# A change to a kernel

A Trainium2 kernel in raw Bass. Each change is traced through the code before it is run; then its result is given, and at the end why.

## The inputs

From the reference program:

~~~python
kernel_name = 'mk_flamingo_gated_d1_seqx_r4_a3a7af'
~~~

The reference program's inputs, by name, type and shape:

~~~text
x: float32 [16, 256, 256]
ctx_1024: float32 [16, 256, 256]
g_xattn: float32 [1]
g_ffn: float32 [1]
L0_xattn_wq: float32 [256, 256]
L0_xattn_wk: float32 [256, 256]
L0_xattn_wv: float32 [256, 256]
L0_ffn_Wg: float32 [8, 256]
L0_ffn_W1: float32 [8, 704, 256]
L0_ffn_W2: float32 [8, 704, 256]
L0_ffn_W3: float32 [8, 256, 704]
~~~

## The kernel

This version passes the check below. Parts that the changes do not touch are left out, as marked.

~~~python
from contextlib import ExitStack
import numpy as np
import concourse.bass as bass
from concourse import mybir
ALU = mybir.AluOpType
ACT = mybir.ActivationFunctionType
F32 = mybir.dt.float32
BF16 = mybir.dt.bfloat16
F16 = mybir.dt.float16
I32 = mybir.dt.int32
U32 = mybir.dt.uint32
AX_X = mybir.AxisListType.X
P = 128
EPS = 1e-5
# ... lines 15 to 21 stand in the diff
    T = B * S
    KD = D // P
    KT = S // P
    NT = T // P
    KF = H // P
    HL = H - KF * P
    KH = KF + 1
    KM = 2 * KF + 1
# ... lines 30 to 33 left out
    ROW = D + 16
    W_AT, ID_AT = D, D + E
    RING = 10
    REGION = T + P
    MOE_TILES = (TOP_K * T + E * (P - 1)) // P
    BANK = 512
    ARENA = 6656
    COUNTED = 8
    COUNT_STEP = 13
    ROWS = 3
# ... lines 44 to 49 left out
    AT_STEP = {2: 0, 3: 1, 5: 2, 6: 3, 8: 4, 9: 5, 11: 6, 12: 7, 14: 8, 15: 9}
    AT_PAIR = {0: 10, 1: 11, 2: 12, 3: 13, 4: 14, 5: 15}
    IN_STEPS = len(AT_STEP)
    STEP_OF = {m: n for n, m in AT_STEP.items()}
# ... lines 54 to 56 left out
    assert EARLY * N2 <= TOP_K * S * COUNTED - E * (N2 - 1) and len(AT_PAIR) + 2 <= EARLY
    assert 2 * LATE >= 2 * LATE_PAIRS + SINGLES + E - 1 and PAIRS == 4 * EARLY and EARLY == 8
    PARTS = [(0, 0), (1, 0), (0, 1)]
# ... lines 60 to 65 stand in the diff
    W2_v = W2T.rearrange("(c p) (e h) -> p c e h", p=P, e=E)
    W3_v = W3T[0:KF * P].rearrange("(k p) e d -> p k e d", p=P)
    W3_w = W3T[KF * P:H]
    xs = nc.dram_tensor("rows_by_expert", (E * REGION, ROW), F32, kind="Internal").ap()
    with ExitStack() as ctx:
        def sb(name, shape, dt=F32):
            return ctx.enter_context(nc.sbuf_tensor(name, shape, dt))
        def sem(name):
            return ctx.enter_context(nc.semaphore(name))
        psum = ctx.enter_context(nc.psum_tensor("psum", [P, 8, BANK], F32))
        bank = [psum[:, i, :] for i in range(8)]
        arena = ctx.enter_context(nc.sbuf_tensor("arena", [P, ARENA], F32))
        def carve(at, shape, rows=P):
            n = int(np.prod(shape))
            assert at + n <= ARENA
            names = " ".join("abcd"[:len(shape)])
            flat = arena[0:rows, at:at + n]
            if len(shape) == 1:
                return flat
            return flat.rearrange(f"p ({names}) -> p {names}", **dict(zip("abcd", shape)))
# ... lines 86 to 90 left out
        halves = sb("halves", [P, 3, E], I32)
        w_scale = sb("w_scale", [P, 2], I32)
# ... lines 93 to 101 stand in the diff
        ones_f = sb("ones_f", [P, P])
        before = sb("before", [P, P], BF16)
# ... lines 104 to 107 left out
        token = sb("token", [P, NT], I32)
# ... lines 109 to 114 left out
        xa = sb("xa", [P, RING * KT, D])
        xn2r = sb("xn2r", [P, ROWS, KT, ROW])
        xn2f = carve(0, [KT, D])
        ctx_s = carve(1024, [2, KD, S])
        stats = sb("stats", [P, 2, KT, 6])
        mv1 = sb("mv1", [P, 2, KT, 2])
        mv2 = sb("mv2", [P, 2, KT, 2])
        var_eps = sb("var_eps", [P, 2, 2 * KT])
# ... lines 123 to 138 stand in the diff
        mask = sb("mask", [P, KT, E], BF16)
        seen = sb("seen", [P, 2, 2, E], BF16)
# ... lines 141 to 145 left out
        left = sb("left", [1, E], I32)
# ... lines 147 to 158 left out
        def x_at(m):
            return KT * (m % RING)
# ... lines 161 to 191 left out
        s_const = sem("s_const")
# ... lines 193 to 195 left out
        s_w = sem("s_w")
# ... lines 197 to 199 left out
        s_qk_copied = sem("s_qk_copied")
# ... lines 201 to 204 left out
        s_half = sem("s_half")
        s_scale = sem("s_scale")
        s_hi12 = sem("s_hi12")
# ... lines 208 to 218 stand in the diff
        s_x = [sem(f"s_x_{k}") for k in range(RING)]
        s_ctx = [sem(f"s_ctx{k}") for k in range(2)]
        s_st1 = sem("s_st1")
        s_st2 = sem("s_st2")
        s_mv1 = sem("s_mv1")
        s_mv2 = sem("s_mv2")
# ... lines 225 to 232 stand in the diff
        s_v_copied = sem("s_v_copied")
        s_sc = sem("s_sc")
        s_raw = sem("s_raw")
        s_max = sem("s_max")
        s_exp = sem("s_exp")
        s_pt = sem("s_pt")
        s_pt_copied = sem("s_pt_copied")
# ... lines 240 to 248 stand in the diff
        s_hot = sem("s_hot")
        s_mask = sem("s_mask")
        s_seen1 = sem("s_seen1")
        s_seen = sem("s_seen")
        s_rank = sem("s_rank")
        s_place = sem("s_place")
# ... lines 255 to 257 left out
        s_cnt = sem("s_cnt")
        s_plan = sem("s_plan")
# ... lines 260 to 269 left out
        s_u = sem("s_u")
        s_silu = sem("s_silu")
# ... lines 272 to 274 left out
        s_y = sem("s_y")
        s_y_copied = sem("s_y_copied")
# ... lines 277 to 294 stand in the diff
        ul_ps = flat_ps[HL:P, KF * N2:KH * N2]
        u_ps = flat_ps[:, KH * N2:KM * N2]
        g1_ps = psum[:, 0:2, 0:HB]
        u1_ps = psum[:, 2:4, 0:HB]
# ... lines 299 to 305 stand in the diff
            if pair(i):
                return [(2 * i + h, i, 2 * k4 + h) for h in range(2)]
# ... lines 308 to 312 left out
        def at_least(eng, s, v):
            if v > 0:
                eng.wait_ge(s, v)
        def live(m):
            return 0 <= m < B
        def half_of(m):
# ... lines 319 to 326 stand in the diff
                expert[u] = eng.snap(held[UNROLL - n + u], min_val=0, max_val=E - 1)
        def over_slots(eng, step, take=lambda i, n: None):
# ... lines 329 to 336 left out
        def _(sp):
            def load_x(m):
                if m >= RING:
                    sp.wait_ge(s_xn2, m - RING + 1)
                    sp.wait_ge(s_x2st[m % 2], 16 * ((m - RING) // 2 + 1))
                sp.dma_start(xa[:, x_at(m):x_at(m) + KT, :], x_v[m]).then_inc(s_x[m % RING], 16)
# ... lines 343 to 348 stand in the diff
                    sp.dma_start(w12_in[:, 0], W1_v[:, :, m // 2, :]).then_inc(s_w12[0], 16)
                else:
                    sp.dma_start(w12_in[:, 1, :, 0:HL], W2_v[:, :, m // 2, HM:H]).then_inc(s_w12[1], 16)
                    sp.dma_start(w12_in[:, 1, :, HL:H], W2_v[:, :, m // 2, 0:HM]).then_inc(s_w12[1], 16)
            def load_w3(e):
                at_least(sp, s_lo3, e)
                sp.dma_start(w3_in[:, 0:KF, :], W3_v[:, :, e, :]).then_inc(s_w3, 16)
                for half in range(2):
                    sp.dma_start(w3_in[half * HL:(half + 1) * HL, KF, :], W3_w[:, e, :]).then_inc(s_w3, 16)
# ... lines 358 to 383 stand in the diff
            sp.wait_ge(s_map, 1)
            for k in range(2):
                sp.wait_ge(s_scat[k], 16 * KT * TOP_K * ((COUNTED + 1 - k) // 2))
                sp.wait_ge(s_x2st[k], 16 * 4)
            pad_at = [sp.alloc_register(f"pad_at_{e}") for e in range(E)]
            def pads():
                sp.wait_ge(s_pad_at, 1)
                sp.load(pad_at, pad_i[0:1, :])
                for e in range(E):
                    at = sp.snap(pad_at[e], min_val=e * REGION, max_val=e * REGION + T)
                    sp.dma_start(xs[bass.ds(at, P), :], zrow[:]).then_inc(s_pad, 16)
            def all_rows():
                for k in range(2):
                    sp.wait_ge(s_scat[k], 16 * KT * TOP_K * (B // 2))
                sp.wait_ge(s_pad, 16 * E)
                sp.wait_ge(s_map, 2)
# ... lines 400 to 416 left out
        def _(pool):
# ... lines 418 to 474 left out
            def low_rows(m):
                r = m % ROWS
                pool.wait_ge(s_xf, m + 1)
                pool.wait_ge(s_xh, m + 1)
                pool.tensor_copy(xn2r[:, r, :, ID_AT].bitcast(I32), token[:, KT * m:KT * m + KT])
                pool.tensor_tensor(xn2r[:, r, :, D // 2:D].bitcast(F16), xn2f,
                                   xn2r[:, r, :, 0:D // 2].bitcast(F16), ALU.subtract).then_inc(s_xn2, 1)
# ... lines 482 to 490 left out
            def add_rows(i, h):
# ... lines 492 to 497 left out
                pool.indirect_dma_start(
                    out=out[:, :], out_offset=bass.IndirectOffsetOnAxis(ap=id_s[:, t8:t8 + 1], axis=0),
                    in_=y_s[:, t8 % 4, :], in_offset=None, compute_op=ALU.add).then_inc(s_add[t % 2], 16)
            for i in range(SLOTS + 1):
# ... lines 502 to 505 left out
                if i == 1:
                    for k in range(2):
                        pool.wait_ge(s_x2st[k], 16 * (B // 2))
                if i >= 2 and pair(i - 2):
                    add_rows(i - 2, 1)
                if i - 1 in AT_PAIR:
# ... lines 512 to 519 stand in the diff
            act.activation(qk[:], z_ps, ACT.Copy).then_inc(s_qk_copied, 1)
            def gates_of_branches():
                act.wait_ge(s_gate, 32)
                act.activation(tanh_g[:], gates[:], ACT.Tanh).then_inc(s_tanh, 1)
# ... lines 524 to 530 stand in the diff
                for t in range(KT):
# ... lines 532 to 540 stand in the diff
                act.dma_start(out_v[m], xa[:, x_at(m):x_at(m) + KT, :]).then_inc(s_x2st[m % 2], 16)
            def exponents(m):
# ... lines 543 to 547 left out
                ins.then_inc(s_exp, 1)
# ... lines 549 to 562 left out
            def copy_turned(i, k):
                n = N2 if pair(i) else P
                act.wait_ge(s_xt, i + 1)
                act.activation(xg_t[:, k, :, :, 0:n], xt_ps[:, :, :, 0:n], ACT.Copy).then_inc(s_xgt, 1)
            for n in range(-1, B):
                k, e = n % 2, n // 2
                if n == 0:
# ... lines 570 to 580 stand in the diff
                    norm_rows(AT_STEP[n])
                if live(n - 2):
# ... lines 583 to 585 left out
                if live(n):
                    act.wait_ge(s_scale, n + 1)
# ... lines 588 to 596 stand in the diff
                    squares(n + 1)
            held = [act.alloc_register(f"expert_{u}") for u in range(UNROLL)]
            expert = {}
            def gate(i, u):
                act.wait_ge(s_g, i + 1)
                at_least(act, s_hmul, i)
                if pair(i):
                    act.activation(act_g[HL:P, KF * N2:KH * N2], gl_ps, ACT.Silu,
                                   scale=w_unscale[0:HL, 0, bass.ds(expert[u], 1)].bitcast(F32))
                    act.activation(act_g[:, 0:KF * N2], g_ps, ACT.Silu,
                                   scale=w_unscale[:, 0, bass.ds(expert[u], 1)].bitcast(F32)).then_inc(s_silu, 1)
                else:
                    act.activation(act_g[:, 0:H].rearrange("p (b h) -> p b h", b=2), g1_ps, ACT.Silu,
                                   scale=w_unscale[:, 0, bass.ds(expert[u], 1)].bitcast(F32)).then_inc(s_silu, 1)
# ... lines 611 to 617 left out
            def copy_product(i, k4, h):
# ... lines 619 to 623 left out
                act.activation(y_s[:, t8 % 4, :], y_ps[t8 % 2], ACT.Copy, scale=wsum[:, t8:t8 + 1]).then_inc(s_y_copied, 1)
            def moe_step(i, j, k4, u, on):
# ... lines 626 to 634 left out
                if on(i - 2) and pair(i - 2):
# ... lines 636 to 642 stand in the diff
                    high(i, k)
                if at == 0:
                    store_rows(B - 2)
# ... lines 646 to 653 left out
        def _(pe):
# ... lines 655 to 661 left out
            pe.wait_ge(s_const, CONSTS)
            def turn(dst, src, rows, cols, ident=ident):
                for c in range(cols):
# ... lines 665 to 672 stand in the diff
                return ins
# ... lines 674 to 683 stand in the diff
            def values(m):
# ... lines 685 to 707 stand in the diff
            def turn_gathered(i, j, k):
                pe.wait_ge(s_row[k], landed(i, j))
                for half in range(2 if pair(i) else 1):
                    for h in range(2):
                        for c in range(KD):
                            at = h * (D // 2) + c * (P // 2)
                            ins = pe.transpose(xt_ps[:, h, c, half * P:(half + 1) * P],
                                               xg[:, k, half, at:at + P // 2].bitcast(F16), ident16[:])
# ... lines 716 to 773 stand in the diff
                    for q, w_part in enumerate((0, 1)):
                        for c in range(KD):
                            for x_part in range(2 - w_part):
                                ins = pe.matmul(flat_ps[:, j * N2:(j + 1) * N2], w12[w_part][:, c, bass.ds(e * (2 * H) + j * P, P)],
                                                xg_t[:, k, x_part, c, :], start=(q == 0 and c == 0 and x_part == 0),
                                                stop=(q == 1 and c == KD - 1))
                return ins
# ... lines 781 to 807 left out
            expert = {}
# ... lines 809 to 815 left out
            def moe_step(i, j, k4, u, on):
                k = k4 % 2
                at = i
                if on(i):
# ... lines 820 to 822 left out
                    at_least(pe, s_h5, i if pair(i) else PAIRS)
                    pe.wait_ge(s_xgt, i + 1)
# ... lines 825 to 830 stand in the diff
                            pe.wait_ge(s_lo12, 2 * E)
                            to_hidden(range(KF, KH), expert[u], k).then_inc(s_g, 1)
                            values(B - 1)
                        else:
                            to_hidden(range(KH), expert[u], k).then_inc(s_g, 1)
                    else:
                        to_hidden_rows(g1_ps[:, 0, 0:HL], HM, HL, expert[u], k)
                        to_hidden_rows(g1_ps[:, 0, HL:HB], 0, HB - HL, expert[u], k)
# ... lines 839 to 880 stand in the diff
                dve.tensor_scalar(scale_at, half_exp, -float(ONE), 203.0 * ONE, ALU.mult, ALU.add).then_inc(s_s, 1)
            def unscale(dst, half_exp, less):
                return dve.tensor_scalar(dst, half_exp, float(ONE), float((51 - less) * ONE), ALU.mult, ALU.add)
            def centre_router():
                dve.wait_ge(s_wg_sum, 1)
# ... lines 886 to 888 left out
                ins.then_inc(s_wg, 1)
# ... lines 890 to 922 left out
            def high_rows(m):
                k = m % 2
                h = half_of(m)
                dve.wait_ge(s_rstd, rstd_made(m))
                dve.scalar_tensor_tensor(out=shift[:, k, :], in0=mv2[:, k, :, 0], scalar=-1.0, in1=rstd[:, h, 0:KT],
                                         op0=ALU.mult, op1=ALU.mult).then_inc(s_shift, 1)
                if m >= ROWS:
                    dve.wait_ge(s_scat[(m - ROWS) % 2], 16 * KT * TOP_K * ((m - ROWS) // 2 + 1))
                for t in range(KT):
# ... lines 932 to 937 stand in the diff
                dve.tensor_tensor(place[:], rank_ps.rearrange("p (t e) -> p t e", t=KT),
                                  region_of[:].unsqueeze(1).to_broadcast([P, KT, E]), ALU.add).then_inc(s_place, 1)
                dve.wait_ge(s_place, m + 1)
                dve.tensor_tensor(placed[:], hot[:], place[:].unsqueeze(2).to_broadcast([P, KT, TOP_K, E]),
                                  ALU.mult).then_inc(s_placed, 1)
                dve.wait_ge(s_placed, m + 1)
                at_least(dve, s_scat[k], 16 * KT * TOP_K * (m // 2))
                with nc.allow_low_precision(reason="whole numbers below 2 ** 24"):
                    dve.tensor_reduce(slot_i[:, k, :], placed[:].rearrange("p t c e -> p (t c) e"), AX_X,
                                      ALU.add).then_inc(s_slot, 1)
# ... lines 948 to 953 stand in the diff
            def residual(m):
# ... lines 955 to 964 stand in the diff
                dve.wait_ge(s_x2, m + 1)
                at_least(dve, s_mv2, m)
# ... lines 967 to 971 left out
                    ins = dve.bn_aggr(mv2[:, m % 2, t, :], stats[:, 1, t, :])
# ... lines 973 to 985 stand in the diff
                                  iota_e[:].unsqueeze(1).unsqueeze(1).to_broadcast([P, KT, TOP_K, E]),
                                  ALU.is_equal).then_inc(s_hot, 1)
                dve.wait_ge(s_hot, m + 1)
                at_least(dve, s_rank, m)
                dve.tensor_tensor(mask[:], hot[:, :, 0, :], hot[:, :, 1, :], ALU.add).then_inc(s_mask, 1)
                dve.wait_ge(s_mask, m + 1)
                at_least(dve, s_seen, m)
# ... lines 993 to 999 stand in the diff
                dve.tensor_tensor(seen[:, 1 - k, 0, :], seen[:, k, 1, :], mask[:, 1, :], ALU.add).then_inc(s_seen, 1)
            def units():
                dve.wait_ge(s_half, B)
# ... lines 1003 to 1008 left out
                dve.scalar_tensor_tensor(out=unscale_y[:], in0=unscale_y[:], scalar=tanh_g[:, 1:2], in1=h_unit[:, 1, :].bitcast(F32),
                                         op0=ALU.mult, op1=ALU.mult).then_inc(s_unit, 1)
            plan = [0]
            def link(ins):
                plan[0] += 1
                ins.then_inc(s_plan, 1)
                dve.wait_ge(s_plan, plan[0])
            def full_pairs():
                plan[0] += 1
                dve.wait_ge(s_plan, plan[0])
                link(dve.tensor_scalar(ntile[:], cnt_i[:], N2.bit_length() - 1, None, ALU.logical_shift_right))
                dve.tensor_scalar(begin[:, 0:E], ntile[:], -float(N2), float(REGION), ALU.mult, ALU.add)
                link(dve.tensor_tensor(early_upto, upto[0:1], ntile[:].unsqueeze(1).to_broadcast([1, E, E]), ALU.mult))
                link(dve.tensor_reduce(ends[:, 0:E], early_upto, AX_X, ALU.add))
                link(dve.tensor_tensor(early_past, ends[:, 0:E].unsqueeze(1).to_broadcast([1, EARLY, E]),
                                       iota_t[:, 0:EARLY].unsqueeze(2).to_broadcast([1, EARLY, E]), ALU.is_le))
                dve.tensor_tensor(early_gaps, early_past, begin[:, 0:E].unsqueeze(1).to_broadcast([1, EARLY, E]), ALU.mult)
                link(dve.tensor_reduce(early_e, early_past, AX_X, ALU.add))
                dve.tensor_copy(e_i[:, 0:EARLY], early_e)
                link(dve.tensor_reduce(early_row, early_gaps, AX_X, ALU.add))
                link(dve.scalar_tensor_tensor(out=early_row, in0=iota_t[:, 0:EARLY], scalar=float(N2), in1=early_row,
                                              op0=ALU.mult, op1=ALU.add))
                early_rows = row_i[:, 0:2 * EARLY].rearrange("p (n h) -> p n h", h=2)
                dve.tensor_copy(early_rows[:, :, 0], early_row)
                dve.tensor_scalar(early_rows[:, :, 1], early_row, float(P), None, ALU.add).then_inc(s_map, 1)
                link(dve.tensor_tensor(done[:], ends[:, 0:E], ntile[:], ALU.subtract))
                dve.tensor_scalar(done[:], done[:], float(EARLY), None, ALU.min)
                link(dve.tensor_scalar(ends[:, 0:E], ends[:, 0:E], float(EARLY), None, ALU.min))
                link(dve.tensor_tensor(done[:], ends[:, 0:E], done[:], ALU.subtract))
# ... lines 1038 to 1049 left out
            def other_slots():
# ... lines 1051 to 1078 left out
                dve.tensor_scalar(row_i[:, 2 * PAIRS:MOE_TILES], late_row[:, LATE_PAIRS:LATE], begin[:, 0:1], pad_f[:, E - 1:E],
                                  ALU.add, ALU.min)
# ... lines 1081 to 1089 stand in the diff
                if n + 1 in AT_STEP and AT_STEP[n + 1] < n - 1:
                    second_moments(AT_STEP[n + 1])
# ... lines 1092 to 1097 left out
                if n == COUNT_STEP:
                    dve.wait_ge(s_cnt, 1)
                    dve.tensor_scalar(cnt_i[:], cnt_ps[0:1], 0.0, None, ALU.add).then_inc(s_plan, 1)
# ... lines 1101 to 1109 left out
                    lo12(n)
                if live(n - 1):
# ... lines 1112 to 1123 stand in the diff
            expert = {}
            def weights_and_rows(i, j, k4, e):
# ... lines 1126 to 1130 left out
                dve.tensor_scalar(wsum[:, at:at + n].unsqueeze(2), meta[:, k, 0:n, bass.ds(e, 1)], unscale_y[:, bass.ds(e, 1)], None,
                                  ALU.mult).then_inc(s_wsum, 1)
# ... lines 1133 to 1135 left out
                dve.tensor_copy(id_s[:, at:at + n].unsqueeze(2), meta[:, k, 0:n, E:E + 1].bitcast(I32)).then_inc(s_id, 1)
            def mixed(i, e):
                dve.wait_ge(s_silu, i + 1)
# ... lines 1139 to 1141 left out
            def combined(i, e):
                dve.wait_ge(s_u, i + 1)
                if pair(i):
                    dve.scalar_tensor_tensor(out=hid[:, 0:KF * N2], in0=u_ps, scalar=h_unit[:, 0, bass.ds(e, 1)].bitcast(F32),
                                             in1=act_g[:, 0:KF * N2], op0=ALU.mult, op1=ALU.mult).then_inc(s_hmul, 1)
                else:
                    dve.wait_ge(s_silu, i + 1)
# ... lines 1149 to 1151 left out
                    dve.scalar_tensor_tensor(out=hid[:, HL:HL + H].rearrange("p (b h) -> p b h", b=2), in0=u1_ps,
                                             scalar=h_unit[:, 0, bass.ds(e, 1)].bitcast(F32),
                                             in1=act_g[:, 0:H].rearrange("p (b h) -> p b h", b=2),
                                             op0=ALU.mult, op1=ALU.mult).then_inc(s_hmul, 1)
            def low(i, k):
# ... lines 1157 to 1159 left out
                dve.tensor_tensor(hid_p[k][0:HL, KF * n:KH * n], full[HL:P, KF * n:KH * n], hid_p[k][HL:P, KF * n:KH * n], ALU.subtract)
                dve.tensor_tensor(hid_p[k][:, KH * n:KM * n], full[:, 0:KF * n], hid_p[k][:, 0:KF * n], ALU.subtract).then_inc(s_lo, 1)
# ... lines 1162 to 1190 stand in the diff
def kernel(x, ctx_1024, g_xattn, g_ffn, L0_xattn_wq, L0_xattn_wk, L0_xattn_wv, L0_ffn_Wg, L0_ffn_W1, L0_ffn_W2, L0_ffn_W3):
    import concourse.bacc as bacc
    from concourse.bass_utils import run_bass_kernel_spmd
# ... lines 1194 to 1205 stand in the diff
        "W3T": np.transpose(L0_ffn_W3, (2, 0, 1)),
    }
# ... lines 1208 to 1217 left out
~~~

## The check

Each version is built for the chip and then run in the instruction-level simulator with its race detector on. The run must end, and the outputs must be finite and agree with the reference within bounds. A version can fail by a data race, a semaphore race, a deadlock, NaN or inf, wrong values, a read of memory that it has not written, or a refusal by the build. The simulator fills memory that was never written with NaN and refuses most reads of bytes that still belong to an earlier tile.

## Change 1, to the kernel above

~~~diff
--- before.py
+++ after.py
@@ -15,7 +15,7 @@
 TOP_K = 2
 ONE = 1 << 23
 XN_EXP = 11
-def gated_cross_attention_and_experts(nc, x, ctxT, g_xattn, g_ffn, wqT, wkT, wv, WgT, W1T, W2T, W3T, out):
+def gated_cross_attention_and_experts(nc, x, xT, ctxT, g_xattn, g_ffn, wqT, wkT, wv, wvT, WgT, W1T, W2T, W3T, out):
     B, S, D = x.shape
     E = WgT.shape[1]
     H = W3T.shape[0]
@@ -60,6 +60,7 @@
     CONSTS = 2
     UNROLL = 8
     x_v = x.rearrange("b (t p) d -> b p t d", p=P)
+    xT_v = xT.rearrange("b (c p) s -> b p c s", p=P)
     ctx_v = ctxT.rearrange("b (c p) s -> b p c s", p=P)
     out_v = out[0:T].rearrange("(b t p) d -> b p t d", p=P, t=KT)
     W1_v = W1T.rearrange("(c p) (e h) -> p c e h", p=P, e=E)
@@ -93,9 +94,9 @@
         w_unscale = sb("w_unscale", [P, 3, E], I32)
         wq_t = carve(5120, [KD, D])
         wk_t = carve(5632, [KD, D])
-        wv_s = sb("wv_s", [P, KD, D])
+        wv_s = sb("wv_s", [P, KD, D + E])
+        wv_t = carve(0, [KD, D])
         wg_s = sb("wg_s", [P, KD, E])
-        wg_c = sb("wg_c", [P, KD, E])
         qk = sb("qk", [P, KD, D])
         ident = sb("ident", [P, P])
         ident16 = sb("ident16", [P, P], F16)
@@ -123,16 +124,18 @@
         rstd = sb("rstd", [P, 2, 2 * KT])
         shift = sb("shift", [P, 2, KT])
         wq_mean = sb("wq_mean", [P, KD])
-        x_t = carve(3072, [KD, S])
-        z_s = carve(3584, [KD, S])
-        v_s = carve(4096, [2, KT, D])
+        x_t = [carve(3072, [KD, S]), carve(2304, [KD, S])]
+        z_s = carve(3584, [KD, S + E])
+        wg_c = z_s[:, :, S:S + E]
+        v_s = carve(4112, [2, KT, D + E])
         nmax = sb("nmax", [P, KT])
         nbias = sb("nbias", [P, 2, KT])
-        probs = carve(5120, [KT, S])
+        probs = carve(5168, [KT, S])
         sums = sb("sums", [P, 2, KT])
         rsum = sb("rsum", [P, KT])
-        probs_t = carve(5632, [KT, S])
-        x2_t = carve(6144, [KD, S])
+        probs_t = carve(5680, [KT, S])
+        logits = carve(6192, [B, KT, E])
+        x_logits = carve(6448, [2, KT, E])
         top8 = sb("top8", [P, KT, 8])
         idx8 = sb("idx8", [P, KT, 8], U32)
         hot = sb("hot", [P, KT, TOP_K, E])
@@ -208,11 +211,16 @@
         s_hi3 = sem("s_hi3")
         s_lo12 = sem("s_lo12")
         s_lo3 = sem("s_lo3")
+        s_wg_in = sem("s_wg_in")
         s_wg_sum = sem("s_wg_sum")
+        s_wvg = sem("s_wvg")
+        s_wvg_copied = sem("s_wvg_copied")
+        s_xw = sem("s_xw")
         s_wg = sem("s_wg")
         s_pool = sem("s_pool")
         s_x2st = [sem(f"s_x2st{k}") for k in range(2)]
         s_xf = sem("s_xf")
+        s_xt_in = [sem(f"s_xt_in{k}") for k in range(2)]
         s_xh = sem("s_xh")
         s_shift = sem("s_shift")
         s_dummy = sem("s_dummy")
@@ -225,8 +233,6 @@
         s_ve = sem("s_ve")
         s_rstd = sem("s_rstd")
         s_xn2 = sem("s_xn2")
-        s_t1 = sem("s_t1")
-        s_t1_copied = sem("s_t1_copied")
         s_z = sem("s_z")
         s_z_copied = sem("s_z_copied")
         s_v = sem("s_v")
@@ -240,9 +246,6 @@
         s_rsum = sem("s_rsum")
         s_pv = sem("s_pv")
         s_x2 = sem("s_x2")
-        s_t2 = sem("s_t2")
-        s_t2_copied = sem("s_t2_copied")
-        s_rt = sem("s_rt")
         s_rcopy = sem("s_rcopy")
         s_top = sem("s_top")
         s_idx = sem("s_idx")
@@ -277,18 +280,19 @@
         s_wsum = sem("s_wsum")
         s_id = sem("s_id")
         s_add = [sem(f"s_add{k}") for k in range(2)]
-        t1_ps = bank[0].rearrange("p (c s) -> p c s", c=KD)
+        pt_ps = bank[0].rearrange("p (t s) -> p t s", t=KT)
         z_ps = bank[1].rearrange("p (c s) -> p c s", c=KD)
-        v_ps = bank[2].rearrange("p (t d) -> p t d", t=KT)
-        sc_ps = bank[3].rearrange("p (t s) -> p t s", t=KT)
-        pt_ps = bank[4].rearrange("p (t s) -> p t s", t=KT)
-        o_ps = bank[5].rearrange("p (t d) -> p t d", t=KT)
-        t2_ps = bank[6].rearrange("p (c s) -> p c s", c=KD)
-        rt_ps = bank[7][:, 0:KT * E]
-        rank_ps = bank[7][:, 64:64 + KT * E]
-        cnt_ps = bank[7][:, 128:128 + E]
-        ssq_ps = bank[7][:, 192:194]
+        v_ps = psum[:, 2:4, 0:D + E]
+        sc_ps = psum[:, 4:6, 0:S]
+        xw_ps = psum[:, 4:6, S:S + E]
+        sc_and_xw_ps = psum[:, 4:6, 0:S + E]
+        last_pt_ps = bank[5].rearrange("p (t s) -> p t s", t=KT)
+        o_ps = psum[:, 6:8, 0:D + E]
+        rank_ps = bank[7][:, 320:320 + KT * E]
+        cnt_ps = bank[7][:, 384:384 + E]
+        ssq_ps = bank[7][:, 448:450]
         wg_sum_ps = bank[6][:, 0:E]
+        wvg_ps = bank[0][:, 0:KD * E].rearrange("p (c e) -> p c e", c=KD)
         flat_ps = psum[:].rearrange("p a b -> p (a b)")
         g_ps = flat_ps[:, 0:KF * N2]
         gl_ps = flat_ps[0:HL, KF * N2:KH * N2]
@@ -299,7 +303,6 @@
         ht_ps = flat_ps[:, 4 * BANK:4 * BANK + KH * P]
         xt_ps = bank[0].bitcast(F16).rearrange("p (h c s) -> p h c s", h=2, c=KD)
         y_ps = [bank[6][:, h * D:(h + 1) * D] for h in range(2)]
-        x10_ps = bank[1].rearrange("p (c s) -> p c s", c=KD)
         def pair(i):
             return i < PAIRS
         def tiles(i, k4):
@@ -319,8 +322,6 @@
             return (STEP_OF[m] + 1) % 2 if m < IN_STEPS else (m + 1) % 2
         def rstd_made(m):
             return STEP_OF[m] + 1 if m < IN_STEPS else B + 1 + m - IN_STEPS
-        def alone(m):
-            return m >= IN_STEPS or STEP_OF[m] - 1 not in AT_STEP
         def take_experts(eng, held, expert, i, n):
             eng.load(held[UNROLL - n:], e_i[0:1, bass.ds(i, n)])
             for u in range(n):
@@ -343,6 +344,9 @@
             def load_ctx(m):
                 at_least(sp, s_v, m - 1)
                 sp.dma_start(ctx_s[:, m % 2], ctx_v[m]).then_inc(s_ctx[m % 2], 16)
+            def load_xt(m):
+                at_least(sp, s_sc, m - 1)
+                sp.dma_start(x_t[m % 2], xT_v[m]).then_inc(s_xt_in[m % 2], 16)
             def load_w12(m):
                 at_least(sp, s_lo12, m - 1)
                 if m % 2 == 0:
@@ -358,26 +362,30 @@
             sp.dma_start(wq_t, wqT.rearrange("(c p) d -> p c d", p=P)).then_inc(s_wq, 16)
             sp.dma_start(wk_t, wkT.rearrange("(c p) d -> p c d", p=P)).then_inc(s_wk, 16)
             load_ctx(0)
+            sp.dma_start(wg_s[:], WgT.rearrange("(c p) e -> p c e", p=P)).then_inc(s_wg_in, 16)
+            load_xt(0)
+            load_w12(0)
+            sp.dma_start(wv_t, wvT.rearrange("(c p) d -> p c d", p=P)).then_inc(s_w, 16)
+            sp.dma_start(wv_s[:, :, 0:D], wv.rearrange("(c p) d -> p c d", p=P)).then_inc(s_w, 16)
             load_x(0)
-            sp.dma_start(wv_s[:], wv.rearrange("(c p) d -> p c d", p=P)).then_inc(s_w, 16)
-            load_x(1)
-            sp.dma_start(wg_s[:], WgT.rearrange("(c p) e -> p c e", p=P)).then_inc(s_w, 16)
             with nc.allow_non_contiguous_dma(reason="one gate to every partition"):
                 sp.dma_start(gates[:, 0:1], g_xattn.rearrange("(a n) -> a n", a=1).to_broadcast([P, 1])).then_inc(s_gate, 16)
                 sp.dma_start(gates[:, 1:2], g_ffn.rearrange("(a n) -> a n", a=1).to_broadcast([P, 1])).then_inc(s_gate, 16)
-            load_w12(0)
+            load_w12(1)
+            load_x(1)
             load_ctx(1)
+            load_xt(1)
+            load_w3(0)
             load_x(2)
             sp.wait_ge(s_const, CONSTS)
             sp.dma_start(out[T:T + P, :], zrow[:, 0:D]).then_inc(s_dummy, 16)
             load_x(3)
-            load_w3(0)
-            load_w12(1)
             for m in range(B):
                 if live(m + 4):
                     load_x(m + 4)
                 if live(m + 2):
                     load_ctx(m + 2)
+                    load_xt(m + 2)
                     load_w12(m + 2)
                 if m % 2 == 1 and live(m + 1):
                     load_w3((m + 1) // 2)
@@ -512,8 +520,6 @@
                     scatter(AT_PAIR[i - 1])
                 if i >= 1:
                     add_rows(i - 1, 0)
-                if i in AT_PAIR:
-                    low_rows(AT_PAIR[i])
         @block.scalar
         def _(act):
             act.wait_ge(s_qk, 1)
@@ -524,7 +530,7 @@
                 act.wait_ge(s_tanh, 1)
             def copy_probs(m):
                 act.wait_ge(s_pt, m + 1)
-                act.activation(probs_t, pt_ps, ACT.Copy).then_inc(s_pt_copied, 1)
+                act.activation(probs_t, pt_ps if m < B - 1 else last_pt_ps, ACT.Copy).then_inc(s_pt_copied, 1)
             def norm_rows(m):
                 act.wait_ge(s_shift, m + 1)
                 at_least(act, s_xn2, m)
@@ -532,9 +538,6 @@
                     ins = act.activation(xn2f[:, t, :], xa[:, x_at(m) + t, :], ACT.Identity,
                                          scale=rstd[:, half_of(m), t:t + 1], bias=shift[:, m % 2, t:t + 1])
                 ins.then_inc(s_xf, 1)
-            def copy_rows(m, at=t2_ps):
-                act.wait_ge(s_t2, m + 1)
-                act.activation(x2_t, at, ACT.Copy).then_inc(s_t2_copied, 1)
             def store_rows(m):
                 act.wait_ge(s_x2, m + 1)
                 at_least(act, s_x2st[m % 2], 16 * (m // 2))
@@ -570,11 +573,12 @@
                     gates_of_branches()
                 if live(n):
                     act.wait_ge(s_z, n + 1)
-                    act.activation(z_s, z_ps, ACT.Copy).then_inc(s_z_copied, 1)
+                    act.activation(z_s[:, :, 0:S], z_ps, ACT.Copy).then_inc(s_z_copied, 1)
+                    if n == 0:
+                        act.wait_ge(s_wvg, 1)
+                        act.activation(wv_s[:, :, D:D + E], wvg_ps, ACT.Copy).then_inc(s_wvg_copied, 1)
                     act.wait_ge(s_v, n + 1)
                     act.activation(v_s[:, k], v_ps, ACT.Copy, scale=tanh_g[:, 0:1]).then_inc(s_v_copied, 1)
-                if n in AT_STEP:
-                    copy_rows(AT_STEP[n])
                 if live(n - 1):
                     copy_probs(n - 1)
                 if n in AT_STEP:
@@ -588,9 +592,6 @@
                     act.activation(w12[0][:, :, n * H:(n + 1) * H], w12_in[:, k], ACT.Copy,
                                    scale=w_scale[:, 0:1].bitcast(F32)).then_inc(s_hi12, 1)
                     exponents(n)
-                if live(n + 1):
-                    act.wait_ge(s_t1, n + 2)
-                    act.activation(x_t, t1_ps, ACT.Copy).then_inc(s_t1_copied, 1)
                 if live(n) and k == 1 and n < B - 1:
                     high3(e)
                 if live(n + 1):
@@ -636,7 +637,6 @@
                     copy_product(i - 2, (k4 - 2) % 4, 1)
                 if at in AT_PAIR:
                     norm_rows(AT_PAIR[at])
-                    copy_rows(AT_PAIR[at], x10_ps)
                 if i >= 0 and on(i + 1):
                     copy_turned(i + 1, 1 - k)
                 if on(i) and pair(i):
@@ -665,8 +665,8 @@
                     for t in range(rows):
                         ins = pe.transpose(dst[:, c, t * P:(t + 1) * P], src[:, t, c * P:(c + 1) * P], ident[:])
                 return ins
-            def product(dst, left, right):
-                for t in range(2):
+            def product(dst, left, right, tiles=(0, 1)):
+                for t in tiles:
                     for c in range(2):
                         ins = pe.matmul(dst[:, t, :], left[:, c, t * P:(t + 1) * P], right[:, c, :],
                                         start=(c == 0), stop=(c == 1))
@@ -674,10 +674,11 @@
             def turn_probs(m):
                 pe.wait_ge(s_exp, m + 1)
                 at_least(pe, s_pt_copied, m)
-                turn(pt_ps, probs, KT, KT).then_inc(s_pt, 1)
+                turn(pt_ps if m < B - 1 else last_pt_ps, probs, KT, KT).then_inc(s_pt, 1)
             def rank(m):
                 pe.wait_ge(s_rcopy, m + 1)
                 pe.wait_ge(s_seen1, m + 1)
+                at_least(pe, s_place, m)
                 pe.matmul(rank_ps, before[:], mask[:].rearrange("p t e -> p (t e)"), start=True, stop=False)
                 pe.matmul(rank_ps, ones[:], seen[:, m % 2].rearrange("p t e -> p (t e)"),
                           start=False, stop=True).then_inc(s_rank, 1)
@@ -685,23 +686,13 @@
                 pe.wait_ge(s_pt_copied, m + 1)
                 pe.wait_ge(s_v_copied, m + 1)
                 at_least(pe, s_x2, m)
-                product(o_ps, probs_t, v_s[:, m % 2]).then_inc(s_pv, 1)
-            def turn_rows(m, to=t2_ps):
-                pe.wait_ge(s_x2, m + 1)
-                at_least(pe, s_t2_copied, m)
-                turn(to, xa[:, x_at(m):x_at(m) + KT, :], KT, KD).then_inc(s_t2, 1)
-            def router(m):
-                pe.wait_ge(s_t2_copied, m + 1)
-                at_least(pe, s_rcopy, m)
-                at_least(pe, s_place, m - (not alone(m)))
-                if m < IN_STEPS:
-                    pe.wait_ge(s_half, STEP_OF[m] + 1)
-                pe.wait_ge(s_wg, 1)
-                for t in range(KT):
-                    for c in range(KD):
-                        ins = pe.matmul(rt_ps[:, t * E:(t + 1) * E], x2_t[:, c, t * P:(t + 1) * P], wg_c[:, c, :],
-                                        start=(c == 0), stop=(c == KD - 1))
-                ins.then_inc(s_rt, 1)
+                product(o_ps, probs_t, v_s[:, m % 2], tiles=(0,))
+                pe.wait_ge(s_half, min(m + 2, B))
+                if m in AT_STEP:
+                    pe.wait_ge(s_place, AT_STEP[m] + 1)
+                if m + 1 == COUNT_STEP:
+                    pe.wait_ge(s_plan, 1)
+                product(o_ps, probs_t, v_s[:, m % 2], tiles=(1,)).then_inc(s_pv, 1)
             def count(m):
                 pe.wait_ge(s_seen, m)
                 pe.matmul(cnt_ps, ones[:], seen[:, m % 2, 0, :], start=True, stop=True).then_inc(s_cnt, 1)
@@ -716,58 +707,49 @@
                 ins.then_inc(s_xt, 1)
             def weight_sum(u):
                 pe.wait_ge(s_sq, u + 1)
-                at_least(pe, s_half, u)
-                if u - 1 in AT_STEP:
-                    pe.wait_ge(s_rcopy, AT_STEP[u - 1] + 1)
-                if u - 2 in AT_STEP:
-                    pe.wait_ge(s_place, AT_STEP[u - 2] + 1)
-                if u == COUNT_STEP + 1:
-                    pe.wait_ge(s_plan, 1)
+                at_least(pe, s_x2, u - 1)
                 w = 1 + u % 2
                 pe.matmul(ssq_ps[:, 0:w], ones_f[:], ssq[:, 0:w], start=True, stop=True).then_inc(s_ssq, 1)
-            for n in range(-1, B):
+            pe.wait_ge(s_wg_in, 16)
+            for c in range(KD):
+                ins = pe.matmul(wg_sum_ps, ones_f[:], wg_s[:, c, :], start=(c == 0), stop=(c == KD - 1))
+            ins.then_inc(s_wg_sum, 1)
+            for n in range(B):
                 k = n % 2
-                if live(n):
-                    if n == 0:
-                        pe.wait_ge(s_qk_copied, 1)
-                    pe.wait_ge(s_ctx[k], 16 * (n // 2) + 16)
-                    at_least(pe, s_z_copied, n)
-                    product(z_ps, qk, ctx_s[:, k]).then_inc(s_z, 1)
-                    at_least(pe, s_v_copied, n)
-                    if n == 0:
-                        pe.wait_ge(s_w, 32)
-                    product(v_ps, ctx_s[:, k], wv_s).then_inc(s_v, 1)
                 if n == 0:
-                    for c in range(KD):
-                        ins = pe.matmul(wg_sum_ps, ones_f[:], wg_s[:, c, :], start=(c == 0), stop=(c == KD - 1))
-                    ins.then_inc(s_wg_sum, 1)
-                if n in AT_STEP:
-                    turn_rows(AT_STEP[n])
+                    pe.wait_ge(s_qk_copied, 1)
+                pe.wait_ge(s_ctx[k], 16 * (n // 2) + 16)
+                at_least(pe, s_z_copied, n)
+                product(z_ps, qk, ctx_s[:, k]).then_inc(s_z, 1)
+                if n == 0:
+                    pe.wait_ge(s_w, 32)
+                    pe.wait_ge(s_wg, 1)
+                    for i in range(KD):
+                        for c in range(KD):
+                            ins = pe.matmul(wvg_ps[:, i, :], wv_t[:, c, i * P:(i + 1) * P], wg_c[:, c, :],
+                                            start=(c == 0), stop=(c == KD - 1))
+                    ins.then_inc(s_wvg, 1)
+                    pe.wait_ge(s_wvg_copied, 1)
+                at_least(pe, s_v_copied, n)
+                product(v_ps, ctx_s[:, k], wv_s).then_inc(s_v, 1)
                 if live(n - 1):
                     turn_probs(n - 1)
-                if live(n):
-                    weight_sum(n)
-                    pe.wait_ge(s_z_copied, n + 1)
-                    pe.wait_ge(s_t1_copied, n + 1)
-                    product(sc_ps, x_t, z_s).then_inc(s_sc, 1)
-                if n in AT_STEP:
-                    router(AT_STEP[n])
-                if live(n):
-                    pe.wait_ge(s_half, n + 1)
                 if n - 1 in AT_STEP:
+                    pe.wait_ge(s_x2, n - 1)
                     rank(AT_STEP[n - 1])
                 if n == COUNT_STEP:
                     count(COUNTED)
+                weight_sum(n)
+                pe.wait_ge(s_z_copied, n + 1)
+                pe.wait_ge(s_xt_in[k], 16 * (n // 2) + 16)
+                at_least(pe, s_exp, n)
+                at_least(pe, s_xw, n)
+                product(sc_and_xw_ps, x_t[k], z_s).then_inc(s_sc, 1)
                 if n == B - 1:
-                    pe.wait_ge(s_t1_copied, B)
+                    pe.wait_ge(s_pt_copied, B - 1)
                     turn_gathered(0, 0, 0)
                 if live(n - 1):
                     values(n - 1)
-                if live(n + 1):
-                    m = n + 1
-                    pe.wait_ge(s_x[m % RING], 16 * (m // RING) + 16)
-                    at_least(pe, s_t1_copied, m)
-                    turn(t1_ps, xa[:, x_at(m):x_at(m) + KT, :], KT, KD).then_inc(s_t1, 1)
             pe.wait_ge(s_map, 1)
             def to_hidden(chunks, e, k):
                 for j in chunks:
@@ -825,6 +807,8 @@
                     if pair(i):
                         if at == 0:
                             to_hidden(range(4), expert[u], k)
+                            pe.wait_ge(s_x2, B - 1)
+                            rank(IN_STEPS - 1)
                             turn_probs(B - 1)
                             pe.wait_ge(s_v_copied, B)
                             to_hidden(range(4, KF), expert[u], k)
@@ -839,42 +823,33 @@
                         to_hidden_rows(g1_ps[:, 1, :], HB - HL, HB, expert[u], k).then_inc(s_g, 1)
                 if on(i - 2) and pair(i - 2):
                     to_output(i - 2, (k4 - 2) % 4, 1, expert[u - 2])
-                if at == 0:
-                    rank(IN_STEPS - 1)
-                if at - 1 in AT_PAIR and at > 0:
-                    rank(AT_PAIR[at - 1])
-                    if AT_PAIR[at - 1] == B - 1:
+                if at in AT_PAIR and at > 0:
+                    rank(AT_PAIR[at])
+                    if AT_PAIR[at] == B - 1:
                         count(B)
                 if on(i):
                     at_least(pe, s_hmul, i)
-                    if at == 0:
-                        to_hidden(range(KH, KM - 1), expert[u], k)
-                        pe.wait_ge(s_x2, B)
-                        to_hidden(range(KM - 1, KM), expert[u], k).then_inc(s_u, 1)
-                    elif pair(i):
+                    if pair(i):
                         to_hidden(range(KH, KM), expert[u], k).then_inc(s_u, 1)
                     else:
                         for b in range(2):
                             ins = to_hidden_rows(u1_ps[:, b, :], H + b * HB, HB, expert[u], k)
                         ins.then_inc(s_u, 1)
-                    if at in AT_PAIR:
-                        pe.wait_ge(s_silu, i + 1)
-                        turn_rows(AT_PAIR[at], x10_ps)
                 if i >= 0 and on(i + 1):
                     at_least(pe, s_silu, i + 1)
                     turn_gathered(i + 1, (i + 1) // 2, 1 - k)
+                if at == 0:
+                    pe.wait_ge(s_x2, B)
+                    rank(AT_PAIR[0])
                 if on(i - 1):
                     if at == 1:
                         pe.wait_ge(s_lo3, E)
                     to_output(i - 1, (k4 - 1) % 4, 0, expert[u - 1])
-                if at in AT_PAIR:
-                    router(AT_PAIR[at])
                 if on(i) and not pair(i):
                     turn_hidden(i)
             over_slots(pe, moe_step, take)
         @block.vector
         def _(dve):
-            dve.wait_ge(s_const, CONSTS)
             def scales(half_exp, ssq_at, scale_at, s_h, s_s, n):
                 dve.tensor_scalar(half_exp, ssq_at.bitcast(I32), 24, None, ALU.logical_shift_right).then_inc(s_h, 1)
                 dve.wait_ge(s_h, n + 1)
@@ -932,6 +907,13 @@
                     ins = dve.tensor_scalar(xn2r[:, m % ROWS, t, 0:D // 2].bitcast(F16), xa[:, x_at(m) + t, :], mv2[:, k, t, 0:1],
                                             rstd[:, h, t:t + 1], ALU.subtract, ALU.mult)
                 ins.then_inc(s_xh, 1)
+            def rest_of_rows(m):
+                r = m % ROWS
+                dve.wait_ge(s_xf, m + 1)
+                dve.wait_ge(s_xh, m + 1)
+                dve.tensor_copy(xn2r[:, r, :, ID_AT].bitcast(I32), token[:, KT * m:KT * m + KT])
+                dve.tensor_tensor(xn2r[:, r, :, D // 2:D].bitcast(F16), xn2f,
+                                  xn2r[:, r, :, 0:D // 2].bitcast(F16), ALU.subtract).then_inc(s_xn2, 1)
             def slots(m):
                 k = m % 2
                 dve.wait_ge(s_rank, m + 1)
@@ -948,6 +930,7 @@
             def maxima(m):
                 dve.wait_ge(s_sc, m + 1)
                 dve.tensor_reduce(nmax[:], sc_ps, AX_X, ALU.max, negate=True).then_inc(s_raw, 1)
+                dve.tensor_copy(x_logits[:, m % 2], xw_ps).then_inc(s_xw, 1)
                 dve.wait_ge(s_raw, m + 1)
                 dve.wait_ge(s_rstd, m + 1)
                 dve.tensor_tensor(nbias[:, m % 2, :], nmax[:], rstd[:, 1 - m % 2, KT:2 * KT], ALU.mult).then_inc(s_max, 1)
@@ -955,10 +938,13 @@
                 dve.wait_ge(s_exp, m + 1)
                 dve.reciprocal(rsum[:], sums[:, m % 2, :]).then_inc(s_rsum, 1)
                 dve.wait_ge(s_rsum, m + 1)
+                dve.wait_ge(s_xw, m + 1)
                 dve.wait_ge(s_pv, m + 1)
                 for t in range(KT):
+                    dve.scalar_tensor_tensor(out=logits[:, m, t, :], in0=o_ps[:, t, D:D + E], scalar=rsum[:, t:t + 1],
+                                             in1=x_logits[:, m % 2, t, :], op0=ALU.mult, op1=ALU.add)
                     x2 = xa[:, x_at(m) + t, :]
-                    ins = dve.scalar_tensor_tensor(out=x2, in0=o_ps[:, t, :], scalar=rsum[:, t:t + 1], in1=x2,
+                    ins = dve.scalar_tensor_tensor(out=x2, in0=o_ps[:, t, 0:D], scalar=rsum[:, t:t + 1], in1=x2,
                                                    op0=ALU.mult, op1=ALU.add)
                 ins.then_inc(s_x2, 1)
             def second_moments(m):
@@ -973,13 +959,13 @@
                 ins.then_inc(s_mv2, 1)
             def choose(m):
                 k = m % 2
-                dve.wait_ge(s_rt, m + 1)
+                dve.wait_ge(s_x2, m + 1)
                 for t in range(KT):
-                    ins = dve.max(top8[:, t, :], rt_ps[:, t * E:(t + 1) * E])
+                    ins = dve.max(top8[:, t, :], logits[:, m, t, :])
                 ins.then_inc(s_top, 1)
                 dve.wait_ge(s_top, m + 1)
                 for t in range(KT):
-                    ins = dve.max_index(idx8[:, t, :], top8[:, t, :], rt_ps[:, t * E:(t + 1) * E])
+                    ins = dve.max_index(idx8[:, t, :], top8[:, t, :], logits[:, m, t, :])
                 ins.then_inc(s_idx, 1)
                 dve.wait_ge(s_idx, m + 1)
                 dve.tensor_tensor(hot[:], idx8[:, :, 0:TOP_K].unsqueeze(3).to_broadcast([P, KT, TOP_K, E]),
@@ -993,7 +979,7 @@
                 dve.tensor_tensor(seen[:, k, 1, :], seen[:, k, 0, :], mask[:, 0, :], ALU.add).then_inc(s_seen1, 1)
                 dve.wait_ge(s_rstd, rstd_made(m))
                 for t in range(KT):
-                    ins = dve.scalar_tensor_tensor(out=xn2r[:, m % ROWS, t, W_AT:W_AT + E], in0=rt_ps[:, t * E:(t + 1) * E],
+                    ins = dve.scalar_tensor_tensor(out=xn2r[:, m % ROWS, t, W_AT:W_AT + E], in0=logits[:, m, t, :],
                                                    scalar=rstd[:, half_of(m), t:t + 1], in1=mask[:, t, :], op0=ALU.mult, op1=ALU.mult)
                 ins.then_inc(s_rcopy, 1)
                 dve.wait_ge(s_seen1, m + 1)
@@ -1081,9 +1067,10 @@
                 link(dve.tensor_tensor(late_dead, late_dead, late_row[:, 0:LATE_PAIRS], ALU.add))
                 dve.tensor_scalar(late_rows[:, :, 1], late_dead, second_at[:, 0:1], pad_f[:, E - 1:E], ALU.add, ALU.min).then_inc(s_map, 1)
             centre()
+            dve.wait_ge(s_const, CONSTS)
             for n in range(-2, B):
                 k, e = n % 2, n // 2
-                if n == 0:
+                if n == -1:
                     centre_router()
                 if live(n + 2):
                     first_moments(n + 2)
@@ -1112,12 +1099,12 @@
                     residual(n - 1)
                 if n + 1 in AT_STEP and AT_STEP[n + 1] == n - 1:
                     second_moments(AT_STEP[n + 1])
+                if n == COUNT_STEP + 1:
+                    full_pairs()
                 if live(n) and n < B - 1:
                     lo12(n)
                     if k == 1:
                         lo3(e)
-                if n == COUNT_STEP + 1:
-                    full_pairs()
             second_moments(IN_STEPS)
             lo3(E - 1)
             held = [dve.alloc_register(f"expert_{u}") for u in range(UNROLL)]
@@ -1162,29 +1149,33 @@
             def moe_step(i, j, k4, u, on):
                 k = k4 % 2
                 at = i
-                chosen = at > 0 and at - 1 in AT_PAIR
-                if chosen:
-                    choose(AT_PAIR[at - 1])
+                m = AT_PAIR.get(at, None)
+                if at == 0:
+                    slots(IN_STEPS - 1)
                 if at + 1 in AT_PAIR and at >= 0:
                     second_moments(AT_PAIR[at + 1])
-                if at in AT_PAIR:
-                    high_rows(AT_PAIR[at])
+                if m is not None:
+                    high_rows(m)
+                    choose(m)
                 if on(i):
                     if pair(i):
                         mixed(i, expert[u])
                     weights_and_rows(i, j, k4, expert[u])
                     if at == 0:
                         residual(B - 1)
-                        slots(IN_STEPS - 1)
-                    if chosen:
-                        if AT_PAIR[at - 1] == B - 1:
+                    if m is not None and at > 0:
+                        slots(m)
+                        if m == B - 1:
                             dve.wait_ge(s_cnt, 2)
-                        slots(AT_PAIR[at - 1])
-                        if AT_PAIR[at - 1] == B - 1:
                             pads()
-                            other_slots()
                     combined(i, expert[u])
                     low(i, k)
+                    if m is not None:
+                        if at == 0:
+                            slots(m)
+                        rest_of_rows(m)
+                        if m == B - 1:
+                            other_slots()
             dve.wait_ge(s_unit, 1)
             dve.wait_ge(s_map, 1)
             over_slots(dve, moe_step, lambda i, n: take_experts(dve, held, expert, i, n))
@@ -1194,12 +1185,14 @@
     e, h, d = L0_ffn_W1.shape
     laid = {
         "x": x,
+        "xT": np.transpose(x, (0, 2, 1)),
         "ctxT": np.transpose(ctx_1024, (0, 2, 1)),
         "g_xattn": g_xattn,
         "g_ffn": g_ffn,
         "wqT": np.transpose(L0_xattn_wq),
         "wkT": np.transpose(L0_xattn_wk),
         "wv": L0_xattn_wv,
+        "wvT": np.transpose(L0_xattn_wv),
         "WgT": np.transpose(L0_ffn_Wg),
         "W1T": np.transpose(L0_ffn_W1, (2, 0, 1)).reshape(d, e * h),
         "W2T": np.transpose(L0_ffn_W2, (2, 0, 1)).reshape(d, e * h),
~~~

### Trace

1. Hunks in order.
- Signature and views: `xT`, `wvT` and `xT_v` are added.
- Buffers: `wv_s` is widened to D+E. `wv_t` is carved at 0. `wg_c` becomes the tail of `z_s`. `x_t` has two buffers (3072, 2304). `v_s` is at 4112, `probs` 5168, `probs_t` 5680, `logits` 6192, `x_logits` 6448. `x2_t` is gone.
- Semaphores: `s_wg_in`, `s_wvg`, `s_wvg_copied`, `s_xw`, `s_xt_in` are new. The `s_t1`, `s_t2` and `s_rt` families are gone.
- PSUM: pt and wvg in bank 0, z in 1, v in 2-3, sc and xw in 4-5, last pt in 5, o in 6-7, rank/cnt/ssq in 7.
- SP: `load_xt`, new load order. Pool: `low_rows` calls removed from the expert slots.
- ACT: copies of x and x2 removed, `wvg` copy added.
- PE: the router is folded into `product`, `values` is split by tile, and rank and count move.
- DVE: `rest_of_rows`, logits in `residual`, `choose` reads SBUF. The order of slots, count wait and pads changes, and the constants wait moves after `centre()`.
- Host: the two transposed inputs.

2. Space, with P=128, KT=KD=2, S=D=256, E=8, B=16. `z_s` is 2*264=528, so 3584..4112. `v_s` is 1056, ending at 5168. `probs` ends at 5680 and `probs_t` at 6192. `logits` is 16*2*8=256, ending at 6448, and `x_logits` ends at 6480, under 6656. `x_t[1]` is 2304..2816, past `ctx_s`, which ends at 2048. Any other occupant of 2048..3072 stands in left-out lines. `v_s` now overlaps the start of `wq_t` (5120). Its first write waits on `s_v`, and PE reaches that only after `s_qk_copied`, so the weight reads are over. `logits` and `x_logits` lie inside the former `x2_t` (6144..6656), which was live through the same slots.

3. Is the algebra right? `wvg_ps[:, i]` sums `wv_t[:, c, i*P:..]`^T times `wg_c[:, c]`, which is wv·wg with input dim i on partitions, matching `wv_s[:, i, D:D+E]`. `v_s` carries tanh on all D+E columns. `residual` gives logits = o·rsum + x·wg, which equals x2·wg. The one-matmul widths are 264 fp32 columns, under 512, and each tile t has its own bank. This closes.

4. First use of each new name. `wg_s`: PE waits `s_wg_in` 16. `wg_c`: DVE writes it in `centre_router` at n=-1 after `s_wg_sum`, and PE waits `s_wg` 1 before wvg. `wv_t` and `wv_s` raise `s_w` to 32 and PE waits 32. The tail of `wv_s` is ordered by `s_wvg_copied`. ACT writes only `z_s[:, :, 0:S]`, so `wg_c` survives. No cycle: the PE sum of wg stands before its loop, and DVE needs only that sum at n=-1.

5. `x_t` ring: `load_xt(2)` waits `s_sc` 1, so buffer 0 has been read. PE at n=2 waits `s_xt_in[0]` 32, at n=15 `s_xt_in[1]` 128. DMA 2 on one semaphore starts after DMA 0 was consumed, so counts cannot mix.

6. Banks 4-5: PE at n waits `s_exp` n and `s_xw` n. DVE copies xw before the `nbias` op that raises `s_max`, so ACT's exponent reads follow the copy; the Trainium skill calls the DVE queue strict FIFO. The final turn of probabilities uses bank 5 after `s_exp` 16. `turn_gathered(0)` takes bank 0 after `s_pt_copied` 15. Chunks 0-3 in slot 0 touch banks 0-1, and chunk 4 (column 1024, bank 2) follows `s_v_copied` 16. These close.

7. Bank 7 in the main loop. `rank` at n waits `s_x2` n-1. `values(n-1)` holds tile 1 back for `s_half`, `s_place` and, at 13, `s_plan`. `weight_sum(n)` follows `rank` with no wait on `s_place`. Can DVE read `rank_ps` during it? That depends on whether DVE waits on `s_ssq` before `slots`; those lines are left out, so no finding rests on it.

8. Bank 7 in the slots. Slot 0: `rank(9)` waits `s_x2` 15. `values(15)` waits `s_place` 10, which DVE meets with `slots(9)` at the top of slot 0. `rank(10)` follows `s_x2` 16. In slots 1..5 `rank(m)` waits `s_place` m, so each rank write follows the previous read.

9. Slot 5, m=15. PE issues `rank(AT_PAIR[at])`, raising `s_rank` to 16, then `count(B)`, which waits only `s_seen` 16 and writes `cnt_ps`, columns 384..391 of bank 7. DVE runs `slots(m)` first, and only then `dve.wait_ge(s_cnt, 2)`. `slots(15)` waits `s_rank` 16 and reads `rank_ps`, columns 320..335 of the same bank, all partitions. Before the change the `s_cnt` wait stood ahead of `slots`, ordering the count before that read.

10. Does anything else order them? `s_seen` 16 comes from `choose(15)`, before `slots(15)`, so it does not make the count follow the read. `mixed` waits `s_silu`, tied to `s_g`, which PE raises before rank and count. `weights_and_rows` has partly unseen waits, though the gathered rows and scales it reads have no link to count. `s_rank` is raised by the matmul before the count. `combined`, which needs `s_u` issued after count, comes after `slots`. Nothing printed orders the pair. The Trainium skill's PSUM page says a TensorE write and a VectorE read of one bank and quadrant at once raise PSUM_COLLISION even at disjoint columns, and advises guarding by bank. In time the count is likely finished well before, since DVE passes `mixed` first, but no semaphore says so.

11. The remaining changes. `s_xn2` is raised by Pool for 0..9 and DVE for 10..15; `norm_rows(10)` waits `s_xn2` 10 and DVE's raise needs `s_xf` 11, so the two sources are ordered. `xn2r` weights are written after `high_rows` waits for the old scatter. `rest_of_rows(m)` waits `s_xf`, which ACT gives in the same slot after `s_shift`; no cycle appears.

12. Weighing: arithmetic, space and starts hold. The one gap visible is `count(16)` writing bank 7 beside `slots(15)` reading it, after the `s_cnt` wait moved behind the read. The forecast is a PSUM bank conflict reported as a data race; the doubt is that the pair is far apart in time, so a check that needs real overlap would let it pass.

Verdict before the run: it fails with a data race (chance of passing: 40 in 100).

### Result

The version failed with a data race.

~~~text
PsumBankConflict: PSUM bank conflict (core 0): DVE READ(psum) and the earlier PE WRITE(psum) both use PSUM bank 7, partitions 0-31, and nothing orders them: the earlier instruction is PE instruction #930 and engine DVE is only synchronized with PE instructions through #929.
Prior Instruction I-5804 :  PE Matmult wait:S[s_seen]>=16 out=[dt.float32@psum_set+3968:[[4096, 128], [1, 8]]] in=[dt.bfloat16@seen_set:[[32, 128], [1, 8]], dt.bfloat16@ones_set:[[128, 128], [1, 128]]] start_tensor_calc=True stop_tensor_calc=True tile_size=(128, 128) tile_position=(0, 0)  update:S[s_cnt]++1
Current Instruction I-18034 : DVE TensorTensor wait:S[s_rank]>=16 out=[dt.float32@place_set:[[16, 128], [1, 16]]] in=[dt.float32@psum_set+3904:[[4096, 128], [1, 16]], dt.float32@region_of_set:[[8, 128], [0, 2], [1, 8]]] op=AluOpType.add  update:S[s_place]++1
~~~

## Trying a fix

Step 9 of the trace found this fault. PE instruction #930 is `count(B)`, column 3968 - 3584 = 384 of bank 7; the DVE read at 3904 is column 320, `rank_ps` in `slots(15)`. `S[s_rank]>=16` reaches only #929. The `s_cnt` wait must precede that read.

~~~diff
--- before.py
+++ after.py
@@ -1165,7 +1165,8 @@
                         residual(B - 1)
                     if m is not None and at > 0:
+                        if m == B - 1:
+                            dve.wait_ge(s_cnt, 2)
                         slots(m)
                         if m == B - 1:
-                            dve.wait_ge(s_cnt, 2)
                             pads()
                     combined(i, expert[u])
~~~

With `s_cnt` at 2 before `slots(15)`, both PE writes of slot 5 precede the DVE read. No cycle appears: `count(B)` needs `s_seen` 16 from `choose(15)`, and `rank(15)` needs `s_place` 15 from slot 4, both earlier on DVE. No count or space changes. The run had already reached slot 5, so the main loop's bank 7 order was accepted. The remaining risk is a later fault in `other_slots`, the single slots or the values. Chance of passing: 86 in 100.

The patched version passed the check.

The run confirms that the wait closes the conflict and that the check finds no second fault behind it; the patched version was not run on a chip. The patch cures the fault. It gives up only the chance for `slots(15)` to start before the count has finished, and takes back one reordered line of the change. No other printed place needs mending.

## Why change 1 failed

The deciding rule is on the Trainium skill's PSUM page and in the message: two engines on one bank and quadrant must be ordered, even at disjoint columns. Before the change the `s_cnt` wait stood ahead of the read and gave that order. Whenever the two overlap, a chip raises `PSUM_COLLISION` and can return wrong data to the reader. How often they would overlap was not run.

The trace in hindsight. The forecast of the trace was right. Steps 9 and 10 decided it, and what they find about the order holds.

One remark was a guess: step 10's "likely finished well before, since DVE passes `mixed` first". Step 10 itself notes that `s_silu` follows from `s_g`, raised before the count, so passing `mixed` bounds nothing. Step 12 reused it as "far apart in time"; the result settles that doubt, since the check objects to the missing order.

Step 7 left a question open on left-out lines. The patched version keeps those lines and passed, so the check found no fault there. Step 2 left 2048..3072 open in the same way.

To carry over. When a wait is moved past a PSUM access, list every instruction of another engine that uses that bank in the same quadrants, other columns included. Check that each one is still ordered before the access or after it, not just the producer of the data read.
